# A change to a kernel

A Trainium2 kernel in raw Bass. Each change is traced through the code before it is run; then its result is given, and at the end why.

## The inputs

From the reference program:

~~~python
kernel_name = 'mk_recurrent_d2_jaxref_r8_7bb7ac'
~~~

The reference program's inputs, by name, type and shape:

~~~text
L0_attn_x: float32 [2, 1024, 128]
L0_attn_Wqkv: float32 [128, 384]
L0_attn_bqkv: float32 [384]
L0_attn_Wproj: float32 [128, 128]
L0_attn_bproj: float32 [128]
L0_ffn_norm_gamma: float32 [128]
L0_ffn_slot_norm_gamma: float32 [128]
L0_ffn_slot_embeds: float32 [8, 64, 128]
L0_ffn_w1: float32 [8, 128, 512]
L0_ffn_b1: float32 [8, 512]
L0_ffn_w2: float32 [8, 512, 128]
L0_ffn_b2: float32 [8, 128]
L1_attn_w_qkv: float32 [384, 128]
L1_attn_b_qkv: float32 [384]
L1_attn_w_out: float32 [128, 128]
L1_attn_b_out: float32 [128]
L1_ffn_wg: float32 [128, 16]
L1_ffn_bg: float32 [16]
L1_ffn_w1: float32 [16, 128, 32]
L1_ffn_b1: float32 [16, 32]
L1_ffn_w2: float32 [16, 32, 128]
L1_ffn_b2: float32 [16, 128]
L1_ffn_gamma: float32 [128]
L1_ffn_beta: float32 [128]
~~~

## The kernel

This version passes the check below. Parts that the changes do not touch are left out, as marked.

~~~python
from contextlib import ExitStack
import concourse.bass as bass
import numpy as np
from concourse import mybir
F32 = mybir.dt.float32
BF16 = mybir.dt.bfloat16
I32 = mybir.dt.int32
ALU = mybir.AluOpType
ACT = mybir.ActivationFunctionType
AX = mybir.AxisListType
P = 128
B, T, E = 2, 1024, 128
NT = B * T // P
TB = T // P
H, D = 16, 8
HG = 4
# ... lines 17 to 30 left out
BANK = 512
LN_EPS = 1e-5
NE0, SL0, HID0 = 8, 64, 512
NB0 = NE0 * SL0 // P
HC0 = HID0 // P
NE1, F1 = 16, 32
FC1 = NE1 * F1 // P
CAP = T // 2
QC = 4
QW = T // QC
ROUNDS = 15
ROUTES = 4
BURST_END = (("hid", NE0 - 1), ("hid1", 1, FC1 - 1), ("hid1", 2, FC1 - 1), ("hid1", 3, FC1 - 1))
UNITS, STEP = [], []
for half in range(2):
    first = 4 * half
# ... lines 47 to 56 left out
NU = len(UNITS)
RING = NU // 3
# ... lines 59 to 65 left out
def place(step, head, j):
    first, count = STEP[step][0], STEP[step][1]
    for u in range(first, first + count):
        for piece in UNITS[u]:
            if piece[0] == j and piece[1] == head:
                return u, piece
# ... lines 72 to 95 stand in the diff
    "xr": (0, "", (("POOL", 3.7),)), "vg": (0, "", (("POOL", 0.46),)), "add": (0, "", (("POOL", 2.6),)),
    "store": (0, "", (("SP", 4.0),)), "ldmax": (0, "", (("SP", 1.3),)), "ldexp": (0, "", (("SP", 4.0),)),
# ... lines 98 to 100 left out
def cost(what):
    kind, arg = what[0], what[1:]
# ... lines 103 to 105 left out
    if kind == "exp":
        return COLUMN * BANK, "A", (("ACT", 0.54),)
    if kind == "pv":
        return COLUMN4 * sum(place(arg[1], 0, j)[1][3] for j in STEP[arg[1]][3]), "", ()
# ... lines 110 to 116 stand in the diff
    L, c = (arg + (0, 0))[:2]
# ... lines 118 to 134 stand in the diff
        return [({"left": "high", "middle": "left", "low": "middle"}[kind],) + arg]
# ... lines 136 to 144 stand in the diff
        return [("emb",)]
    if kind == "lt":
        return [("xrT", 2 * (L // NB0) + 1), ("xrT", 2 * (L // NB0)), ("embT",)] + ([("disp", L - 2, 1)] if L >= 2 else [])
# ... lines 148 to 158 stand in the diff
        return [("hid", 2 * L + 1)]
# ... lines 160 to 182 stand in the diff
        return [("routes", ROUTES - 1)]
    if kind == "count":
        return [("total", L - 1)] if L else [("rT",)]
    if kind == "total":
        return [("count", L)]
    if kind == "limit":
        return [("total", ROUNDS - 1)]
# ... lines 190 to 202 stand in the diff
    if kind == "ldexp":
        return [("ldmax", n)] + ([("exp", n - 2, NU - 1)] if n >= 2 else [])
# ... lines 205 to 212 left out
    if kind == "exp":
        unit = n * NU + u - RING
# ... lines 215 to 236 left out
    if kind == "res":
        return [("add", 1, L)]
    return []
def streams():
# ... lines 241 to 266 stand in the diff
    made.append([("shift", n) for n in groups])
    made.append([("exp", n, u) for n in groups for u in range(NU)])
    made.append([("mask", n, s) for n in groups for s in range(NS) if STEP[s][4]])
# ... lines 270 to 277 left out
def schedule():
    rows = streams()
    price, tail, users, follows = {}, {}, {}, {}
    for row in rows:
        for k, what in enumerate(row):
# ... lines 283 to 287 left out
        pe, ring, takers = price[what]
        return pe + sum(us + HOP for _, us in takers) + (LAND if takers and takers[0][0] == "SP" or what[0] == "shift" else 0.0)
    def behind(what):
        pe, ring, takers = price[what]
# ... lines 292 to 294 left out
        return max(ends, default=0.0)
    stack = list(price)
    while stack:
        what = stack[-1]
# ... lines 299 to 305 left out
    clock = dict.fromkeys(ENGINES, 0.0)
    size = {"A": 3, "D": 2}
    rings = {"A": [0.0] * 3, "D": [0.0] * 2}
# ... lines 309 to 315 stand in the diff
            what = row[-1]
            kind = what[0]
            if burst and kind != burst and (kind == "exp" or kind in GELU or kind in ("silu", "es", "lt", "lg")):
# ... lines 319 to 333 stand in the diff
        kind = what[0]
        pe, ring, takers = price[what]
# ... lines 336 to 340 left out
        for engine, us in takers:
# ... lines 342 to 347 left out
        if kind in GELU:
# ... lines 349 to 351 left out
CELL, UNIT, NTH = {}, {}, {}
for what in ORDER:
    if cost(what)[1] == "A":
        CELL[what] = len(CELL)
    elif cost(what)[1] == "D":
        UNIT[what] = len(UNIT)
    NTH[what] = 1 + sum(w[0] == what[0] for w in NTH)
def summed(n, step):
    return n * NS + step + 1
def refine(eng, own, src, guess, work):
    for _ in range(3):
        own.link(eng.tensor_tensor(work, guess, guess, ALU.mult))
        own.link(eng.tensor_tensor(work, work, src, ALU.mult))
        own.link(eng.tensor_scalar(work, work, -0.5, 1.5, ALU.mult, ALU.add))
        own.link(eng.tensor_tensor(guess, guess, work, ALU.mult))
def normalise(eng, src, dst, mv, scale, tiles):
    for t in tiles:
        last = eng.tensor_scalar(dst[:, t, :], src[:, t, :], mv[:, t, 0:1], scale[:, t:t + 1], ALU.subtract, ALU.mult)
    return last
# ... lines 371 to 373 left out
    def link(self, ins):
        self.n += 1
        ins.then_inc(self.sem, 1)
        self.eng.wait_ge(self.sem, self.n)
# ... lines 378 to 380 left out
def block_kernel(nc, a, out):
    ctx = ExitStack()
    with ctx:
        def sb(name, shape, dt=F32):
            return ctx.enter_context(nc.sbuf_tensor(name, shape, dt))
        def sem(name):
            return ctx.enter_context(nc.semaphore(name))
# ... lines 388 to 390 left out
        xn = sb("xn", [P, NT, E])
        xnT = sb("xnT", [P, NT * P])
        rot = sb("rot", [P, 2, T])
        gate = sb("gate", [P, NT, E])
        ident = sb("ident", [P, P])
        identb = sb("identb", [P, P], BF16)
        maskq = sb("maskq", [P, P], BF16)
        stat = sb("stat", [P, 7, 16])
        root = sb("root", [P, 2, 3, NT])
        eroot = sb("eroot", [P, 3, NB0])
        mv = sb("mv", [P, NT, 2])
# ... lines 402 to 404 left out
        wqk = sb("wqk", [P, 2, E])
        wv = sb("wv", [P, E])
        wp = sb("wp", [P, E])
        bqk = sb("bqk", [P, 2])
        bv = sb("bv", [P, 2])
        bpb = sb("bpb", [P, E])
        rope = sb("rope", [P, 2, 2, BANK])
# ... lines 412 to 421 left out
        attT = sb("attT", [P, 2, BANK])
# ... lines 423 to 425 left out
        top = sb("top", [P, 2, HG, TB])
        shift = sb("shift", [P, 2, HG, TB], BF16)
# ... lines 428 to 435 left out
        F = sb("F", [P, 9984])
        xr = F[:, 0:2048].rearrange("p (t e) -> p t e", t=NT)
        dispT = F[:, 2048:4096].rearrange("p (r t) -> p r t", r=2)
        disp = F[:, 4096:6144].rearrange("p (r i c) -> p r i c", r=2, i=TB)
        slotsT = F[:, 6144:7168].rearrange("p (b c) -> p b c", b=B)
# ... lines 441 to 443 left out
        eo = F[:, 8704:9728].rearrange("p (b k d) -> p b k d", b=B, k=NB0)
# ... lines 445 to 448 left out
        combT = F[:, 2048:4096].rearrange("p (r k c) -> p r k c", r=4, k=NB0)
        rw1 = F[:, 0:512]
        rw2 = F[:, 512:1024].rearrange("p (f d) -> p f d", f=FC1)
        spread = F[:, 1024:3072].bitcast(BF16).rearrange("p (q b f c) -> p q b f c", q=QC, b=B, f=FC1)
        rb2 = F[:, 3072:4096].rearrange("p (q b d) -> p q b d", q=QC, b=B)
        gam1 = F[:, 4096:4224]
        bet1 = F[:, 4224:4352]
        blocksum = F[:, 4352:4480]
        before = F[:, 4480:4608]
        bgb = F[:, 4608:4624]
        wg = F[:, 4624:4640]
# ... lines 460 to 464 left out
        taken = F[:, 5176:5432]
        takenb = F[:, 5432:5560].bitcast(BF16)
        hit, greater, equal, prefix, nought = (F[:, 5560 + 256 * n:5816 + 256 * n] for n in range(5))
        sc = [w.rearrange("p (t e) -> p t e", t=NT) for w in (taken, hit, greater, equal, prefix, nought)]
        rhid = F[:, 5560:9656].rearrange("p (s t) -> p s t", s=2 * FC1)
        ps = ctx.enter_context(nc.psum_tensor("ps", [P, 8, BANK], F32))
        def bank(n):
            return ps[:, n, :]
        def quarter(n, k):
            return ps[:, n, P * k:P * k + P]
# ... lines 475 to 477 left out
        s_ident, s_masks, s_rot = sem("identity_in"), sem("masks_in"), sem("rotation_in")
# ... lines 479 to 483 left out
        s_units_full = sem("units_full")
        s_units_read = [sem(f"units_read{s}") for s in range(2)]
        s_cells_full, s_cells_read = sem("cells_full"), sem("cells_read")
        s_stat, s_norm, s_xr = sem("row_moments"), sem("normed"), sem("soft_xr")
        s_embstat, s_emb = sem("slot_moments"), sem("soft_emb")
        s_summed, s_high, s_left, s_middle, s_low = (sem(w) for w in ("summed", "high", "less_high", "middle", "low"))
# ... lines 490 to 495 left out
        s_colmax, s_colsum, s_diag, s_rowmax, s_rsum = sem("column_max"), sem("column_sum"), sem("column_scaled"), sem("row_max"), sem("row_scale")
        s_silu = sem("gate_ready")
        s_logit, s_es, s_route, s_count = sem("logits"), sem("logit_exps"), sem("route"), sem("count")
        s_limit, s_taken, s_lnstat, s_ln = sem("limit"), sem("taken"), sem("z_moments"), sem("z_scaled")
# ... lines 500 to 503 left out
        def _(sp):
# ... lines 505 to 514 left out
            for what in ORDER:
# ... lines 516 to 549 left out
                elif kind == "shift":
                    n, = arg
                    sp.wait_ge(s_cells_read, CELL[what] + 1)
                    for part in range(2):
                        sp.dma_start(qop[KR + part:KR + part + 1, n % 2, :, :],
                                     shiftT[HG * TB * part:HG * TB * part + HG * TB, :]).then_inc(s_shift_in[n % 2], 16)
# ... lines 556 to 568 stand in the diff
                elif kind == "ldwB":
                    last = UNIT["proj", 0, 3]
                    sp.wait_ge(s_units_read[last % 2], last // 2 + 1)
# ... lines 572 to 578 stand in the diff
                        sp.dma_start(dst, a[name]).then_inc(s_f1, 16)
                elif kind == "res":
                    c, = arg
                    b, half = divmod(c, 2)
# ... lines 583 to 587 left out
        def _(pool):
# ... lines 589 to 593 left out
            for what in ORDER:
# ... lines 595 to 601 stand in the diff
                    L, c, n = arg
                    pool.wait_ge(s_summed, NTH["sum", L, c, n])
                    pool.wait_ge(s_high, NTH["high", L, c, n])
                    pool.tensor_tensor(rope[:, 0, n, :], rope[:, 0, n, :], third[:, c % 2, n, 0, :],
                                       ALU.subtract).then_inc(s_left, 1)
                elif kind == "low":
                    L, c, n = arg
                    pool.wait_ge(s_left, NTH["left", L, c, n])
# ... lines 610 to 621 stand in the diff
                    for k in range(NB0):
                        last = pool.tensor_scalar(semb[:, k, :], semb[:, k, :], eroot[:, 1, k:k + 1], None, ALU.mult)
                    own.link(last)
                    pool.tensor_tensor(semb, semb, gam0[:, 1:2, :].to_broadcast([P, NB0, E]), ALU.mult).then_inc(s_emb, 1)
                elif kind == "xr":
# ... lines 627 to 633 stand in the diff
                    pool.tensor_tensor(xr[:, four, :], xr[:, four, :], gam0[:, 0:1, :].to_broadcast([P, 4, E]),
                                       ALU.mult).then_inc(s_xr, 1)
# ... lines 636 to 642 left out
                elif kind == "mask":
                    n, step = arg
                    first, number = STEP[step][0], STEP[step][1]
                    slot = first % RING
# ... lines 647 to 667 left out
                elif kind == "add":
                    L, c = arg
                    four = slice(4 * c, 4 * c + 4)
                    unit = UNIT["proj", L, c]
# ... lines 672 to 675 left out
                elif kind == "diag":
                    u, = arg
                    pool.wait_ge(s_colsum, NTH["diag", u])
# ... lines 679 to 691 stand in the diff
                                    (identb, "identb", s_masks), (maskq, "maskq", s_masks),
                                    (wp, "wp0", s_wB), (bpb, "bpb0", s_wB), (bv, "bv", s_bv)):
                act.dma_start(dst[:], a[name]).then_inc(done, 16)
            for what in ORDER:
                kind, arg = what[0], what[1:]
                at = 4 + CELL.get(what, 0) % 3
# ... lines 698 to 728 left out
                elif kind == "disp":
                    u, half = arg
                    act.wait_ge(s_cells_full, CELL[what] + 1)
                    act.activation(disp[:, u % 2, 4 * half:4 * half + 4, :].rearrange("p i c -> p (i c)"), bank(at), ACT.Copy
# ... lines 733 to 740 stand in the diff
                    act.wait_ge(s_cells_full, CELL[what] + 1)
                    if e >= 4:
                        act.wait_ge(s_units_full, UNIT["eo", (e - 4) // 2] + 1)
# ... lines 744 to 746 left out
                elif kind == "lg":
# ... lines 748 to 753 left out
                    last.then_inc(s_units_read[pair // 2], 1)
                elif kind == "ct":
                    t, = arg
# ... lines 757 to 775 stand in the diff
                    c = arg[1]
                    act.wait_ge(s_cells_full, CELL[what] + 1)
                    act.wait_ge(s_bv, 16)
                    act.activation(attT[:, c % 2, :], bank(at), ACT.Identity, bias=bv[:, arg[0]:arg[0] + 1]).then_inc(s_cells_read, 1)
                elif kind == "es":
                    act.wait_ge(s_logit, 1)
                    act.activation(sc[1], sc[0], ACT.Exp).then_inc(s_es, 1)
                elif kind == "hid1":
# ... lines 784 to 790 stand in the diff
                    n, u = arg
                    act.wait_ge(s_cells_full, CELL[what] + 1)
# ... lines 793 to 814 left out
        def _(dve):
# ... lines 816 to 860 left out
            for what in ORDER:
                kind, arg = what[0], what[1:]
                unit = UNIT.get(what, 0)
                pair = 2 * (unit % 2)
                if kind == "stat":
                    L, c = arg
                    kinds, four = slice(0, 1 if L else 2), slice(4 * c, 4 * c + 4)
# ... lines 868 to 873 left out
                    if L == 0:
                        own.link(dve.reciprocal(root[:, 1, 0, four], root[:, 0, 0, four]))
# ... lines 876 to 901 stand in the diff
                        dve.memset(kop[64:KM, r], 1.0).then_inc(s_ones, 1)
# ... lines 903 to 943 left out
                elif kind == "heads":
                    L, b = arg
                    n = NG * L + GB * b + GB - 1
# ... lines 947 to 961 stand in the diff
                    routes(arg[0])
                elif kind == "rT":
                    dve.wait_ge(s_units_full, unit + 1)
# ... lines 965 to 994 left out
                elif kind == "offs":
                    dve.wait_ge(s_units_full, unit + 1)
                    dve.tensor_scalar(need[:, :], bank(pair)[:, 0:1], -1.0, float(CAP), ALU.mult, ALU.add
                                      ).then_inc(s_units_read[pair // 2], 1)
                    dve.wait_ge(s_units_read[pair // 2], unit // 2 + 1)
                    own.link(dve.scalar_tensor_tensor(equal, prefix, need[:, :], equal, ALU.is_le, ALU.mult))
# ... lines 1001 to 1016 stand in the diff
                elif kind == "max":
# ... lines 1018 to 1022 left out
                    dst = maxes[:, heads:heads + 2]
                    if pattern < 4:
                        src, dst = both, dst[:, :, 4 + pattern, 0]
                    elif pattern < 6:
                        i = 2 + 4 * (pattern - 4)
                        src, dst = both.rearrange("p h (n c) -> p h n c", n=2), dst[:, :, i:i + 2, 1]
# ... lines 1029 to 1041 left out
        def _(pe):
            def mm(out_, lhsT, rhs, first=True, last=True):
                return pe.matmul(out_, lhsT, rhs, start=first, stop=last)
            for what in ORDER:
                kind, arg = what[0], what[1:]
                cell, unit = CELL.get(what, 0), UNIT.get(what, 0)
                at, pair = 4 + cell % 3, 2 * (unit % 2)
                if what in CELL:
                    wait(pe, s_cells_read, cell - 2)
                if what in UNIT:
                    wait(pe, s_units_read[unit % 2], unit // 2)
# ... lines 1053 to 1059 stand in the diff
                elif kind == "v":
                    L, c = arg
                    pe.wait_ge(s_cells_read, CELL["xT", L, c] + 1)
                    pe.wait_ge(s_wA, 48 * (L + 1))
                    for k in range(4):
                        t = 4 * c + k
# ... lines 1066 to 1077 stand in the diff
                    for k in range(4):
                        last = pe.transpose(quarter(at, k), xr[:, 4 * c + k, :], ident[:, :])
                    last.then_inc(s_cells_full, 1)
                elif kind == "embT":
                    pe.wait_ge(s_emb, 1)
                    for k in range(NB0):
                        last = pe.transpose(quarter(at, k), semb[:, k, :], ident[:, :])
                    last.then_inc(s_cells_full, 1)
                elif kind == "lt":
# ... lines 1087 to 1091 left out
                elif kind == "disp":
                    u, half = arg
                    pe.wait_ge(s_diag, NTH["diag", u])
                    for k in range(4):
                        i = 4 * half + k
# ... lines 1097 to 1110 stand in the diff
                    last.then_inc(s_cells_full, 1)
                elif kind == "eo":
                    k, = arg
                    pe.wait_ge(s_cells_read, CELL["hid", 2 * k + 1] + 1)
                    for b in range(B):
                        for c in range(HC0):
                            for e in (2 * k, 2 * k + 1):
                                low = SL0 * (e % 2)
# ... lines 1119 to 1129 left out
                elif kind == "ct":
                    t, = arg
                    exped = UNIT["lg", t // 2]
                    pe.wait_ge(s_units_read[exped % 2], exped // 2 + 1)
                    for k in range(NB0):
# ... lines 1135 to 1149 stand in the diff
                    pe.wait_ge(s_heads, NTH["heads", L, c // 2])
# ... lines 1151 to 1154 left out
                elif kind == "proj":
                    L, c = arg
                    pe.wait_ge(s_wB, 32 * (L + 1))
                    pe.wait_ge(s_cells_read, CELL["attT", L, c] + 1)
                    for k in range(4):
# ... lines 1160 to 1169 stand in the diff
                    flat = two_banks(pair).rearrange("p n c -> p (n c)")
                    for i in range(TB):
# ... lines 1172 to 1181 left out
                elif kind == "hid1":
# ... lines 1183 to 1185 left out
                    mm(bank(at), rw1[:, P * f:P * f + P], xnT[:, BANK * c:BANK * c + BANK], True, False)
                    for j in range(2):
# ... lines 1188 to 1202 stand in the diff
                    pe.wait_ge(s_mload[r], 32 * (n // 2 + 1))
                    pe.wait_ge(s_masks, 32)
# ... lines 1205 to 1264 left out
    row = np.arange(P)
# ... lines 1266 to 1270 left out
    unit = np.arange(P)
# ... lines 1272 to 1275 left out
    unit = 1 << np.arange(2 * ROUNDS - 2, -1, -2)
# ... lines 1277 to 1281 left out
    for L in range(2):
# ... lines 1283 to 1307 left out
    rb2 = np.zeros((QC, B, NE1, QC, B, E), np.float32)
# ... lines 1309 to 1328 left out
~~~

## The check

Each version is built for the chip and then run in the instruction-level simulator with its race detector on. The run must end, and the outputs must be finite and agree with the reference within bounds. A version can fail by a data race, a semaphore race, a deadlock, NaN or inf, wrong values, a read of memory that it has not written, or a refusal by the build. The simulator fills memory that was never written with NaN and refuses most reads of bytes that still belong to an earlier tile.

## Change 1, to the kernel above

~~~diff
--- before.py
+++ after.py
@@ -72,24 +72,24 @@
 def summed_steps(unit):
     n, u = divmod(unit, NU)
     return n * NS + next(k for k in range(NS) if u < STEP[k][0] + STEP[k][1]) + 1
-HOP, TILING, COLUMN, COLUMN4, LAND = 0.2, 0.1, 0.000425, 0.0017, 4.0
+HOP, TILING, COLUMN, COLUMN4, LAND, SLACK = 0.2, 0.1, 0.000425, 0.0017, 4.0, 0.0
 ENGINES = ("PE", "ACT", "DVE", "POOL", "SP")
 GELU = ("hid", "hid1")
 COST = {
-    "xT": (0.46, "A", (("ACT", 0.6),)), "v": (0.9, "A", (("ACT", 0.6),)), "qk": (1.75, "D", (("DVE", 4.5),)),
+    "xT": (0.46, "A", (("ACT", 0.6),)), "v": (0.9, "A", (("ACT", 0.6),)), "qk": (0.88, "D", (("DVE", 2.25),)),
     "xrT": (0.46, "A", (("ACT", 0.6),)), "embT": (0.46, "A", (("ACT", 0.6),)),
     "lt": (1.75, "D", (("DVE", 1.25), ("ACT", 1.3))), "disp": (0.46, "A", (("ACT", 0.6),)),
-    "slot": (1.88, "A", (("ACT", 0.3),)), "hid": (1.04, "A", (("ACT", 1.5),)), "eo": (1.7, "D", (("DVE", 0.43),)),
+    "slot": (0.92, "A", (("ACT", 0.25),)), "hid": (1.04, "A", (("ACT", 1.5),)), "eo": (1.7, "D", (("DVE", 0.43),)),
     "lg": (1.72, "D", (("DVE", 1.25), ("ACT", 1.8))), "ct": (0.49, "A", (("ACT", 0.6),)),
-    "mix": (3.68, "A", (("ACT", 1.5),)), "attT": (0.5, "A", (("ACT", 0.6),)), "proj": (0.95, "D", (("DVE", 0.7),)),
-    "wg": (3.5, "D", (("DVE", 1.7),)), "rT": (0.9, "D", (("DVE", 1.7),)), "total": (0.25, "D", (("DVE", 0.9),)),
+    "mix": (0.92, "A", (("ACT", 0.37),)), "attT": (0.5, "A", (("ACT", 0.6),)), "proj": (0.95, "D", (("DVE", 0.7),)),
+    "wg": (0.9, "D", (("DVE", 0.3),)), "logit": (0, "", (("DVE", 0.9),)), "rT": (0.9, "D", (("DVE", 1.7),)), "total": (0.25, "D", (("DVE", 0.9),)),
     "offs": (0.5, "D", (("DVE", 1.7),)), "hid1": (1.08, "A", (("ACT", 0.7),)),
-    "z": (4.47, "D", (("DVE", 0.7),)), "shift": (0.15, "A", (("ACT", 0.3),)), "out": (0.48, "A", (("ACT", 0.3),)),
+    "z": (1.12, "D", (("DVE", 0.3),)), "shift": (0.15, "A", (("ACT", 0.3),)), "out": (0.48, "A", (("ACT", 0.3),)),
     "stat": (0, "", (("DVE", 2.8),)), "embstat": (0, "", (("DVE", 9.5),)),
     "emb": (0, "", (("POOL", 6.0),)),
     "diag": (0, "", (("DVE", 0.2), ("POOL", 2.0))), "rs": (0, "", (("DVE", 0.2),)), "heads": (0, "", (("DVE", 1.0), ("POOL", 2.0))),
     "routes": (0, "", (("DVE", 2.3),)), "count": (0, "", (("DVE", 1.7),)), "limit": (0, "", (("DVE", 2.2),)),
-    "lnstat": (0, "", (("DVE", 2.8),)), "ln": (0, "", (("POOL", 8.2),)), "top": (0, "", (("DVE", 0.3), ("POOL", 0.5))),
+    "lnstat": (0, "", (("DVE", 2.8),)), "lnroot": (0, "", (("POOL", 2.4),)), "ln": (0, "", (("POOL", 1.6),)), "top": (0, "", (("DVE", 0.3), ("POOL", 0.5))),
     "high": (0, "", (("ACT", 0.63),)), "middle": (0, "", (("ACT", 0.63),)), "silu": (0, "", (("ACT", 3.7),)),
     "es": (0, "", (("ACT", 0.4),)), "pvout": (0, "", (("ACT", 0.6),)),
     "sum": (0, "", (("POOL", 1.27),)), "left": (0, "", (("POOL", 1.16),)), "low": (0, "", (("POOL", 1.16),)),
@@ -110,7 +110,9 @@
     if kind == "mask":
         return 0, "", (("POOL", 0.16 * STEP[arg[1]][1] * len(STEP[arg[1]][4])),)
     if kind == "norm":
-        return 0, "", (("POOL", 5.5) if arg[0] else ("DVE", 4.0),)
+        return 0, "", (("POOL", 0.8) if arg[0] else ("DVE", 0.42),)
+    if kind == "root":
+        return 0, "", (("POOL", 2.4) if arg[0] else ("DVE", 2.3),)
     return COST[kind]
 def needs(what):
     kind, arg = what[0], what[1:]
@@ -118,17 +120,19 @@
     n, u = L, c
     if kind == "stat":
         return [("add", 0, c)] if L else []
+    if kind == "root":
+        return [("stat", L, c)]
     if kind == "norm":
-        return [("stat", L, c)]
+        return [("root", L, c)]
     if kind == "xT":
-        return [("norm", L, c)]
+        return [("norm", L, c, 3)]
     if kind == "v":
         return [("xT", L, c)] + ([("vg", 4 * (c // 2) + 3), ("ldwA",)] if L else [])
     if kind == "qk":
         before = (L, c - 1) if c else (L - 1, 3)
-        return [("v", L, c)] + ([("low",) + before + (n,) for n in range(2)] if before[0] >= 0 else [])
+        return [("v", L, c)] + ([("low",) + before + (arg[2],)] if before[0] >= 0 else [])
     if kind == "sum":
-        return [("qk", L, c)]
+        return [("qk",) + arg]
     if kind == "high":
         return [("sum",) + arg] + ([("store", L, c - 2)] if c >= 2 else [("store", 0, c + 2)] if L else [])
     if kind in ("left", "middle", "low"):
@@ -136,9 +140,9 @@
     if kind == "store":
         return [("low", L, c, 0), ("low", L, c, 1)]
     if kind == "xr":
-        return [("norm", 0, L)]
+        return [("norm", 0, L, 3)]
     if kind == "xrT":
-        return [("xr", L), ("qk", 0, L)]
+        return [("xr", L), ("qk", 0, L, 1)]
     if kind == "emb":
         return [("embstat",)]
     if kind == "embT":
@@ -148,11 +152,11 @@
     if kind == "diag":
         return [("lt", L)] + ([("disp", L - 2, 1)] if L >= 2 else [])
     if kind == "disp":
-        return [("diag", L)] + ([("slot", L - 2)] if L >= 2 else [])
+        return [("diag", L)] + ([("slot", L - 2, 1)] if L >= 2 else [])
     if kind == "slot":
         return [("disp", L, 1)]
     if kind == "ldw":
-        return [("slot", B * NB0 - 1)] + ([("eo", (L - 4) // 2)] if L >= 4 else [])
+        return [("slot", B * NB0 - 1, 1)] + ([("eo", (L - 4) // 2)] if L >= 4 else [])
     if kind == "hid":
         return [("ldw", L)] + ([("eo", (L - 4) // 2)] if L >= 4 else [])
     if kind == "eo":
@@ -160,23 +164,25 @@
     if kind == "lg":
         return [("eo", NB0 - 1)] + ([("ct", 2 * L - 3)] if L >= 2 else [])
     if kind == "ct":
-        return [("lg", L // 2)] + ([("mix", L // 4 - 1)] if L >= 4 else [])
+        return [("lg", L // 2)] + ([("mix", L - 4)] if L >= 4 else [])
     if kind == "rs":
         return [("lg", 2 * L + 1)]
     if kind == "mix":
-        return [("rs", L), ("ct", 4 * L + 3)]
+        return [("rs", L // 4), ("ct", L)]
     if kind == "silu":
-        return [("ln", 2 * c), ("ln", 2 * c + 1)] if L else [("mix", 2 * c + 1)]
+        return [("ln", 2 * c, 3), ("ln", 2 * c + 1, 3)] if L else [("mix", TB * c + TB - 1)]
     if kind == "ldwA":
-        return [("qk", 0, 3)]
+        return [("qk", 0, 3, 1)]
     if kind == "ldwB":
         return [("proj", 0, 3)]
     if kind == "ldf1":
-        return [("mix", 3)]
+        return [("mix", NT - 1)]
     if kind == "wg":
-        return [("xT", 1, c) for c in range(4)] + [("ldf1",)]
+        return [("xT", 1, L), ("ldf1",)]
+    if kind == "logit":
+        return [("wg", 3)]
     if kind == "es":
-        return [("wg",)]
+        return [("logit",)]
     if kind == "routes":
         return [("routes", L - 1)] if L else [("es",)]
     if kind == "rT":
@@ -190,13 +196,15 @@
     if kind == "offs":
         return [("limit",)]
     if kind == "hid1":
-        return [("offs",)] + ([("z", L - 2)] if L >= 2 else [])
+        return [("offs",)] + ([("z", L - 2, 3)] if L >= 2 else [])
     if kind == "z":
         return [("hid1", L, FC1 - 1)]
     if kind == "lnstat":
-        return [("z", L)]
+        return [("z", L, 3)]
+    if kind == "lnroot":
+        return [("lnstat", L)]
     if kind == "ln":
-        return [("lnstat", L)]
+        return [("lnroot", L)]
     if kind == "ldmax":
         return [("store", n // NG, 2 * (n // GB % 2) + 1), ("store", n // NG, 2 * (n // GB % 2))] + (
             [("max", n - 2, NM - 1)] if n >= 2 else [])
@@ -241,26 +249,29 @@
     made = []
     for L in range(2):
         for c in range(4):
-            made.append([("stat", L, c), ("norm", L, c), ("xT", L, c), ("v", L, c), ("qk", L, c)])
+            made.append([("stat", L, c), ("root", L, c)] + [("norm", L, c, k) for k in range(4)] + [
+                ("xT", L, c), ("v", L, c), ("qk", L, c, 0), ("qk", L, c, 1)])
             made += [[(kind, L, c, n) for kind in ("sum", "high", "left", "middle", "low")] for n in range(2)]
         made.append([("store", L, c) for c in range(4)])
     made += [[("xr", c), ("xrT", c)] for c in range(4)]
     made.append([("embstat",), ("emb",), ("embT",)])
     made.append([("lt", u) for u in range(B * NB0)])
     made.append([("diag", u) for u in range(B * NB0)])
-    made.append([w for u in range(B * NB0) for w in (("disp", u, 0), ("disp", u, 1), ("slot", u))])
+    made.append([w for u in range(B * NB0) for w in (("disp", u, 0), ("disp", u, 1), ("slot", u, 0), ("slot", u, 1))])
     made.append([("ldw", e) for e in range(NE0)])
     made.append([("hid", e) for e in range(NE0)])
     made.append([("eo", k) for k in range(NB0)])
     made.append([("lg", p) for p in range(NT // 2)])
     made.append([("ct", t) for t in range(NT)])
-    made.append([w for m in range(4) for w in (("rs", m), ("mix", m))])
+    made.append([("rs", m) for m in range(4)])
+    made.append([("mix", t) for t in range(NT)])
     made.append([("silu", L, b) for L in range(2) for b in range(B)])
     made += [[("ldwA",)], [("ldwB",)], [("ldf1",)]]
-    made.append([("wg",), ("es",)] + [("routes", n) for n in range(ROUTES)] + [("rT",)] + [
+    made.append([("wg", c) for c in range(4)] + [("logit",), ("es",)] + [("routes", n) for n in range(ROUTES)] + [("rT",)] + [
         w for k in range(ROUNDS) for w in (("count", k), ("total", k))] + [("limit",), ("offs",)])
     made.append([("hid1", c, f) for c in range(4) for f in range(FC1)])
-    made += [[("z", c), ("lnstat", c), ("ln", c)] for c in range(4)]
+    made.append([("z", c, k) for c in range(4) for k in range(4)])
+    made += [[("lnstat", c), ("lnroot", c)] + [("ln", c, k) for k in range(4)] for c in range(4)]
     groups = range(2 * NG)
     made += [[("ldmax", n) for n in groups], [("ldexp", n) for n in groups], [("vg", n) for n in groups]]
     made.append([w for n in groups for w in [("max", n, u) for u in range(NM)] + [("top", n)]])
@@ -309,7 +320,7 @@
     waiting = [row[::-1] for row in rows]
     tiling, burst = None, None
     while any(waiting):
-        ready, placed = [], None
+        ready = []
         for row in waiting:
             if not row or any(w not in done for w in needs(row[-1])):
                 continue
@@ -319,15 +330,19 @@
                 continue
             pe, ring, takers = price[what]
             at = max([done[w] + HOP for w in needs(what)], default=0.0)
-            if not pe and at <= max(clock["PE"], clock[takers[0][0]]):
-                placed = (at, what, row)
-                break
             if ring:
                 at = max(at, rings[ring][-size[ring]] + HOP)
             ready.append((at, what, row))
-        if placed is None:
-            now = [r for r in ready if r[0] <= clock["PE"] and price[r[1]][0]]
-            placed = max(now, key=lambda r: tail[r[1]]) if now else min(ready, key=lambda r: (r[0], -tail[r[1]]))
+        now = [r for r in ready if r[0] <= clock["PE"]]
+        idle = [r for r in now if not price[r[1]][0] and clock[price[r[1]][2][0][0]] <= clock["PE"] + SLACK]
+        turn = max(now, key=lambda r: tail[r[1]], default=None)
+        fed = [r for r in now if price[r[1]][0]]
+        if idle:
+            placed = max(idle, key=lambda r: tail[r[1]])
+        elif turn:
+            placed = turn if not fed or not price[turn[1]][0] else max(fed, key=lambda r: tail[r[1]])
+        else:
+            placed = min(ready, key=lambda r: (r[0], -tail[r[1]]))
         at, what, row = placed
         row.pop()
         order.append(what)
@@ -556,13 +571,13 @@
                 elif kind == "ldw":
                     e, = arg
                     if e < 4:
-                        sp.wait_ge(s_cells_full, CELL["slot", B * NB0 - 1] + 1)
+                        sp.wait_ge(s_cells_full, CELL["slot", B * NB0 - 1, 1] + 1)
                     else:
                         sp.wait_ge(s_units_full, UNIT["eo", (e - 4) // 2] + 1)
                     sp.dma_start(w1s[:, e % 4, :], a["w1_0"][:, e, :]).then_inc(s_we[e % 4], 16)
                     sp.dma_start(w2s[:, e % 4], a["w2_0"][:, e]).then_inc(s_we[e % 4], 16)
                 elif kind == "ldwA":
-                    last = UNIT["qk", 0, 3]
+                    last = UNIT["qk", 0, 3, 1]
                     sp.wait_ge(s_units_read[last % 2], last // 2 + 1)
                     for dst, name in ((wqk, "wqk1"), (wv, "wv1"), (bqk, "bqk1")):
                         sp.dma_start(dst[:], a[name]).then_inc(s_wA, 16)
@@ -572,7 +587,7 @@
                     for dst, name in ((wp, "wp1"), (bpb, "bpb1")):
                         sp.dma_start(dst[:], a[name]).then_inc(s_wB, 16)
                 elif kind == "ldf1":
-                    sp.wait_ge(s_cells_read, CELL["mix", 3] + 1)
+                    sp.wait_ge(s_cells_read, CELL["mix", NT - 1] + 1)
                     for dst, name in ((wg, "wg"), (bgb, "bgb"), (rw1, "rw1"), (rw2, "rw2"), (rb1, "rb1"), (rb2, "rb2"),
                                       (gam1, "gam1"), (bet1, "bet1"), (blocksum, "blocksum"), (before, "before"),
                                       (rank, "rank"), (steps, "steps"), (spread, "spread")):
@@ -595,7 +610,7 @@
                 kind, arg = what[0], what[1:]
                 if kind == "sum":
                     L, c, n = arg
-                    unit = UNIT["qk", L, c]
+                    unit = UNIT["qk", L, c, n]
                     pool.wait_ge(s_units_read[unit % 2], unit // 2 + 1)
                     pool.tensor_tensor(rope[:, 0, n, :], rope[:, 0, n, :], rope[:, 1, n, :], ALU.add).then_inc(s_summed, 1)
                 elif kind == "left":
@@ -610,12 +625,13 @@
                     pool.wait_ge(s_middle, NTH["middle", L, c, n])
                     pool.tensor_tensor(third[:, c % 2, n, 2, :], rope[:, 0, n, :], third[:, c % 2, n, 1, :],
                                        ALU.subtract).then_inc(s_low, 1)
+                elif kind == "root" and arg[0]:
+                    L, c = arg
+                    pool.wait_ge(s_stat, NTH["stat", L, c])
+                    refine(pool, own, *(root[:, 0, n, 4 * c:4 * c + 4] for n in range(3)))
                 elif kind == "norm" and arg[0]:
-                    L, c = arg
-                    four = slice(4 * c, 4 * c + 4)
-                    pool.wait_ge(s_stat, NTH["stat", L, c])
-                    refine(pool, own, *(root[:, 0, n, four] for n in range(3)))
-                    normalise(pool, x, xn, mv, root[:, 0, 1, :], range(4 * c, 4 * c + 4)).then_inc(s_norm, 1)
+                    L, c, k = arg
+                    normalise(pool, x, xn, mv, root[:, 0, 1, :], range(4 * c + k, 4 * c + k + 1)).then_inc(s_norm, 1)
                 elif kind == "emb":
                     pool.wait_ge(s_embstat, 1)
                     refine(pool, own, *(eroot[:, n, :] for n in range(3)))
@@ -627,7 +643,7 @@
                     c, = arg
                     four = slice(4 * c, 4 * c + 4)
                     pool.wait_ge(s_f0, 48)
-                    pool.wait_ge(s_norm, NTH["norm", 0, c])
+                    pool.wait_ge(s_norm, NTH["norm", 0, c, 3])
                     for t in range(4 * c, 4 * c + 4):
                         last = pool.tensor_scalar(xr[:, t, :], xn[:, t, :], root[:, 1, 1, t:t + 1], None, ALU.mult)
                     own.link(last)
@@ -679,13 +695,15 @@
                     pool.tensor_scalar(dispT[:, u % 2, :], dispT[:, u % 2, :], stat[:, 3, u:u + 1], None, ALU.mult
                                        ).then_inc(s_diag, 1)
                 elif kind == "ln":
+                    c, k = arg
+                    t = 4 * c + k
+                    own.link(normalise(pool, gate, gate, mv, root[:, 0, 1, :], range(t, t + 1)))
+                    own.link(pool.tensor_tensor(gate[:, t, :], gate[:, t, :], gam1, ALU.mult))
+                    pool.tensor_tensor(gate[:, t, :], gate[:, t, :], bet1, ALU.add).then_inc(s_ln, 1)
+                elif kind == "lnroot":
                     c, = arg
-                    four = gate[:, 4 * c:4 * c + 4, :]
                     pool.wait_ge(s_lnstat, NTH["lnstat", c])
                     refine(pool, own, *(root[:, 0, n, 4 * c:4 * c + 4] for n in range(3)))
-                    own.link(normalise(pool, gate, gate, mv, root[:, 0, 1, :], range(4 * c, 4 * c + 4)))
-                    own.link(pool.tensor_tensor(four, four, gam1.unsqueeze(1).to_broadcast([P, 4, E]), ALU.mult))
-                    pool.tensor_tensor(four, four, bet1.unsqueeze(1).to_broadcast([P, 4, E]), ALU.add).then_inc(s_ln, 1)
         @block.scalar
         def _(act):
             for dst, name, done in ((ident, "ident", s_ident), (wqk, "wqk0", s_wA), (wv, "wv0", s_wA), (bqk, "bqk0", s_wA),
@@ -733,8 +751,9 @@
                                    ).then_inc(s_cells_read, 1)
                 elif kind == "slot":
                     b, k = divmod(arg[0], NB0)
+                    first = P * k + SL0 * arg[1]
                     act.wait_ge(s_cells_full, CELL[what] + 1)
-                    act.activation(slotsT[:, b, P * k:P * k + P], quarter(at, 0), ACT.Copy).then_inc(s_cells_read, 1)
+                    act.activation(slotsT[:, b, first:first + SL0], bank(at)[:, 0:SL0], ACT.Copy).then_inc(s_cells_read, 1)
                 elif kind == "hid":
                     e, = arg
                     act.wait_ge(s_f0, 48)
@@ -757,19 +776,16 @@
                     act.wait_ge(s_cells_full, CELL[what] + 1)
                     act.activation(combT[:, t % 4].rearrange("p k c -> p (k c)"), bank(at), ACT.Copy).then_inc(s_cells_read, 1)
                 elif kind == "mix":
-                    m, = arg
-                    act.wait_ge(s_rsum, NTH["rs", m])
+                    t, = arg
+                    act.wait_ge(s_rsum, NTH["rs", t // 4])
                     act.wait_ge(s_cells_full, CELL[what] + 1)
-                    for k in range(4):
-                        t = 4 * m + k
-                        last = act.activation(gate[:, t, :], quarter(at, k), ACT.Copy, scale=stat[:, 4, t:t + 1])
-                    last.then_inc(s_cells_read, 1)
+                    act.activation(gate[:, t, :], quarter(at, 0), ACT.Copy, scale=stat[:, 4, t:t + 1]).then_inc(s_cells_read, 1)
                 elif kind == "silu":
                     L, b = arg
                     if L:
-                        act.wait_ge(s_ln, max(NTH["ln", 2 * b], NTH["ln", 2 * b + 1]))
+                        act.wait_ge(s_ln, max(NTH["ln", 2 * b, 3], NTH["ln", 2 * b + 1, 3]))
                     else:
-                        act.wait_ge(s_cells_read, CELL["mix", 2 * b + 1] + 1)
+                        act.wait_ge(s_cells_read, CELL["mix", TB * b + TB - 1] + 1)
                     eight = gate[:, TB * b:TB * b + TB, :]
                     act.activation(eight, eight, ACT.Silu).then_inc(s_silu, 1)
                 elif kind == "attT":
@@ -784,7 +800,7 @@
                     c, f = arg
                     act.wait_ge(s_cells_full, CELL[what] + 1)
                     if c >= 2:
-                        act.wait_ge(s_units_full, UNIT["z", c - 2] + 1)
+                        act.wait_ge(s_units_full, UNIT["z", c - 2, 3] + 1)
                     act.activation(rhid[:, FC1 * (c % 2) + f, :], bank(at), ACT.Gelu, bias=rb1[:, f:f + 1]
                                    ).then_inc(s_cells_read, 1)
                 elif kind == "exp":
@@ -876,26 +892,26 @@
                         own.link(dve.tensor_tensor(root[:, 1, 0, four], root[:, 1, 0, four], mv[:, four, 1], ALU.mult))
                         own.link(dve.tensor_scalar(root[:, 1, 0, four], root[:, 1, 0, four], 1e-24 / E, None, ALU.max))
                     guess(root[:, kinds, 1, four], root[:, kinds, 0, four]).then_inc(s_stat, 1)
-                elif kind == "norm" and arg[0] == 0:
+                elif kind == "root" and arg[0] == 0:
                     L, c = arg
                     four = slice(4 * c, 4 * c + 4)
                     dve.wait_ge(s_stat, NTH["stat", L, c])
                     refine(dve, own, *(root[:, :, n, four] for n in range(3)))
-                    normalise(dve, x, xn, mv, root[:, 0, 1, :], range(4 * c, 4 * c + 4)).then_inc(s_norm, 1)
+                elif kind == "norm" and arg[0] == 0:
+                    L, c, k = arg
+                    normalise(dve, x, xn, mv, root[:, 0, 1, :], range(4 * c + k, 4 * c + k + 1)).then_inc(s_norm, 1)
                 elif kind == "qk":
-                    L, c = arg
+                    L, c, n = arg
                     dve.wait_ge(s_units_full, unit + 1)
                     dve.wait_ge(s_rot, 16)
+                    if L or c:
+                        dve.wait_ge(s_low, NTH[("low", L, c - 1, n) if c else ("low", 0, 3, n)])
                     half = P // 2
                     span = slice(BANK * (c % 2), BANK * (c % 2) + BANK)
-                    for n in range(2):
-                        if L or c:
-                            dve.wait_ge(s_low, NTH[("low", L, c - 1, n) if c else ("low", 0, 3, n)])
-                        dve.scalar_tensor_tensor(rope[:, 0, n, :], bank(pair + n), bqk[:, n:n + 1], rot[:, 0, span],
-                                                 ALU.add, ALU.mult)
-                        for src, dst in ((slice(half, P), slice(0, half)), (slice(0, half), slice(half, P))):
-                            last = dve.scalar_tensor_tensor(rope[dst, 1, n, :], ps[src, pair + n, :], bqk[src, n:n + 1],
-                                                            rot[src, 1, span], ALU.add, ALU.mult)
+                    dve.scalar_tensor_tensor(rope[:, 0, n, :], bank(pair), bqk[:, n:n + 1], rot[:, 0, span], ALU.add, ALU.mult)
+                    for src, dst in ((slice(half, P), slice(0, half)), (slice(0, half), slice(half, P))):
+                        last = dve.scalar_tensor_tensor(rope[dst, 1, n, :], ps[src, pair, :], bqk[src, n:n + 1],
+                                                        rot[src, 1, span], ALU.add, ALU.mult)
                     last.then_inc(s_units_read[pair // 2], 1)
                 elif kind == "embstat":
                     for r in range(2):
@@ -947,15 +963,17 @@
                     dve.wait_ge(s_cells_read, CELL["out", n, 1] + 1)
                     dve.reciprocal(rden[:, :, :, :], raw[:, :, :, :, D]).then_inc(s_rden, 1)
                 elif kind == "wg":
-                    logit, row = sc[0], stat[:, 6, :]
-                    wide = [P, NT, NE1]
+                    c, = arg
                     dve.wait_ge(s_units_full, unit + 1)
-                    ins = dve.tensor_tensor(logit, bank(pair)[:, 0:NT * NE1].rearrange("p (t e) -> p t e", t=NT),
-                                            bgb.unsqueeze(1).to_broadcast(wide), ALU.add)
-                    ins.then_inc(s_units_read[pair // 2], 1)
-                    dve.wait_ge(s_units_read[pair // 2], unit // 2 + 1)
-                    own.link(dve.tensor_reduce(row, logit, AX.X, ALU.max))
-                    dve.tensor_tensor(logit, logit, row.unsqueeze(2).to_broadcast(wide), ALU.subtract).then_inc(s_logit, 1)
+                    dve.tensor_tensor(sc[0][:, 4 * c:4 * c + 4, :], bank(pair)[:, 0:4 * NE1].rearrange("p (t e) -> p t e", t=4),
+                                      bgb.unsqueeze(1).to_broadcast([P, 4, NE1]), ALU.add).then_inc(s_units_read[pair // 2], 1)
+                elif kind == "logit":
+                    row = stat[:, 6, :]
+                    for c in range(4):
+                        made = UNIT["wg", c]
+                        dve.wait_ge(s_units_read[made % 2], made // 2 + 1)
+                    own.link(dve.tensor_reduce(row, sc[0], AX.X, ALU.max))
+                    dve.tensor_tensor(sc[0], sc[0], row.unsqueeze(2).to_broadcast([P, NT, NE1]), ALU.subtract).then_inc(s_logit, 1)
                 elif kind == "routes":
                     if arg[0] == 0:
                         dve.wait_ge(s_es, 1)
@@ -1001,16 +1019,15 @@
                     own.link(dve.tensor_tensor(taken, greater, equal, ALU.add))
                     dve.tensor_scalar(takenb, taken, -1.0, None, ALU.add).then_inc(s_taken, 1)
                 elif kind == "z":
-                    c, = arg
+                    t = 4 * arg[0] + arg[1]
                     dve.wait_ge(s_units_full, unit + 1)
-                    dve.tensor_tensor(gate[:, 4 * c:4 * c + 4, :], xn[:, 4 * c:4 * c + 4, :],
-                                      bank(pair).rearrange("p (t e) -> p t e", t=4), ALU.add
-                                      ).then_inc(s_units_read[pair // 2], 1)
+                    dve.tensor_tensor(gate[:, t, :], xn[:, t, :], quarter(pair, 0), ALU.add).then_inc(s_units_read[pair // 2], 1)
                 elif kind == "lnstat":
                     c, = arg
-                    made = UNIT["z", c]
                     four = slice(4 * c, 4 * c + 4)
-                    dve.wait_ge(s_units_read[made % 2], made // 2 + 1)
+                    for k in range(4):
+                        made = UNIT["z", c, k]
+                        dve.wait_ge(s_units_read[made % 2], made // 2 + 1)
                     moments(gate, bnst, mv, range(4 * c, 4 * c + 4))
                     own.link(dve.tensor_scalar(root[:, 0, 0, four], mv[:, four, 1], LN_EPS, None, ALU.add))
                     guess(root[:, 0, 1, four], root[:, 0, 0, four]).then_inc(s_lnstat, 1)
@@ -1053,7 +1070,7 @@
                 if kind == "xT":
                     L, c = arg
                     pe.wait_ge(s_ident, 16)
-                    pe.wait_ge(s_norm, NTH["norm", L, c])
+                    pe.wait_ge(s_norm, NTH["norm", L, c, 3])
                     for k in range(4):
                         last = pe.transpose(quarter(at, k), xn[:, 4 * c + k, :], ident[:, :])
                     last.then_inc(s_cells_full, 1)
@@ -1066,12 +1083,10 @@
                         last = mm(quarter(at, k), xnT[:, P * t:P * t + P], wv[:, :])
                     last.then_inc(s_cells_full, 1)
                 elif kind == "qk":
-                    L, c = arg
+                    L, c, n = arg
                     pe.wait_ge(s_cells_read, CELL["xT", L, c] + 1)
                     pe.wait_ge(s_wA, 48 * (L + 1))
-                    for n in range(2):
-                        last = mm(bank(pair + n), wqk[:, n, :], xnT[:, BANK * c:BANK * c + BANK])
-                    last.then_inc(s_units_full, 1)
+                    mm(bank(pair), wqk[:, n, :], xnT[:, BANK * c:BANK * c + BANK]).then_inc(s_units_full, 1)
                 elif kind == "xrT":
                     c, = arg
                     pe.wait_ge(s_xr, NTH["xr", c])
@@ -1097,14 +1112,15 @@
                         last = pe.transpose(quarter(at, k), dispT[:, u % 2, P * i:P * i + P], ident[:, :])
                     last.then_inc(s_cells_full, 1)
                 elif kind == "slot":
-                    u, = arg
+                    u, half = arg
                     pe.wait_ge(s_cells_read, CELL["disp", u, 1] + 1)
                     for i in range(TB):
-                        last = mm(quarter(at, 0), xr[:, u // NB0 * TB + i, :], disp[:, u % 2, i, :], i == 0, i == TB - 1)
+                        last = mm(bank(at)[:, 0:SL0], xr[:, u // NB0 * TB + i, :], disp[:, u % 2, i, SL0 * half:SL0 * half + SL0],
+                                  i == 0, i == TB - 1)
                     last.then_inc(s_cells_full, 1)
                 elif kind == "hid":
                     e, = arg
-                    pe.wait_ge(s_cells_read, CELL["slot", B * NB0 - 1] + 1)
+                    pe.wait_ge(s_cells_read, CELL["slot", B * NB0 - 1, 1] + 1)
                     pe.wait_ge(s_we[e % 4], 32 * (e // 4 + 1))
                     for c in range(HC0):
                         last = mm(quarter(at, c), w1s[:, e % 4, P * c:P * c + P], slotsT[:, :, SL0 * e:SL0 * e + SL0])
@@ -1135,15 +1151,13 @@
                         last = pe.transpose(quarter(at, k), comb[:, t // 2 % 2, t % 2, P * k:P * k + P], ident[:, :])
                     last.then_inc(s_cells_full, 1)
                 elif kind == "mix":
-                    m, = arg
+                    t, = arg
                     for k in range(NB0):
                         made = UNIT["eo", k]
                         pe.wait_ge(s_units_read[made % 2], made // 2 + 1)
-                    pe.wait_ge(s_cells_read, CELL["ct", 4 * m + 3] + 1)
-                    for j in range(4):
-                        t = 4 * m + j
-                        for k in range(NB0):
-                            last = mm(quarter(at, j), combT[:, t % 4, k, :], eo[:, t // TB, k, :], k == 0, k == NB0 - 1)
+                    pe.wait_ge(s_cells_read, CELL["ct", t] + 1)
+                    for k in range(NB0):
+                        last = mm(quarter(at, 0), combT[:, t % 4, k, :], eo[:, t // TB, k, :], k == 0, k == NB0 - 1)
                     last.then_inc(s_cells_full, 1)
                 elif kind == "attT":
                     L, c = arg
@@ -1160,10 +1174,12 @@
                         last = mm(quarter(pair, k), attT[:, c % 2, P * k:P * k + P], wp[:, :])
                     last.then_inc(s_units_full, 1)
                 elif kind == "wg":
-                    pe.wait_ge(s_cells_read, max(CELL["xT", 1, c] for c in range(4)) + 1)
+                    c, = arg
+                    pe.wait_ge(s_cells_read, CELL["xT", 1, c] + 1)
                     pe.wait_ge(s_f1, 16 * 13)
-                    for t in range(NT):
-                        last = mm(bank(pair)[:, NE1 * t:NE1 * t + NE1], xnT[:, P * t:P * t + P], wg)
+                    for k in range(4):
+                        t = 4 * c + k
+                        last = mm(bank(pair)[:, NE1 * k:NE1 * k + NE1], xnT[:, P * t:P * t + P], wg)
                     last.then_inc(s_units_full, 1)
                 elif kind == "rT":
                     pe.wait_ge(s_route, 1)
@@ -1188,15 +1204,13 @@
                         last = mm(bank(at)[:, QW * j:QW * j + QW], spread[:, 2 * (c % 2) + j, c // 2, f, :], takenb, False, j == 1)
                     last.then_inc(s_cells_full, 1)
                 elif kind == "z":
-                    c, = arg
+                    c, k = arg
                     pe.wait_ge(s_cells_read, CELL["hid1", c, FC1 - 1] + 1)
-                    for k in range(4):
-                        b, i = divmod(4 * c + k, TB)
-                        for f in range(FC1):
-                            mm(quarter(pair, k), rhid[:, FC1 * (c % 2) + f, P * k:P * k + P], rw2[:, f, :], f == 0, False)
-                        q, half = divmod(i, 2)
-                        last = mm(quarter(pair, k), taken[:, P * half:P * half + P], rb2[:, q, b, :], False, True)
-                    last.then_inc(s_units_full, 1)
+                    b, i = divmod(4 * c + k, TB)
+                    for f in range(FC1):
+                        mm(quarter(pair, 0), rhid[:, FC1 * (c % 2) + f, P * k:P * k + P], rw2[:, f, :], f == 0, False)
+                    q, half = divmod(i, 2)
+                    mm(quarter(pair, 0), taken[:, P * half:P * half + P], rb2[:, q, b, :], False, True).then_inc(s_units_full, 1)
                 elif kind == "max":
                     n, u = arg
                     r, heads, pieces, diagonal = n % 2, (2 * (u % 2), 2 * (u % 2) + 1), PATTERN[u // 2], u // 2 >= 7
~~~

### Trace

1. Hunks in order.
 - Cost tables and SLACK: scheduler prices only. `root`, `logit` and `lnroot` become kinds.
 - `needs`: `norm` gains k; `qk` gains n; `slot` gains a half; `mix` is per tile; `wg` per c; `z` and `ln` per (c,k).
 - `streams`: matching rows; `rs` leaves the `mix` row.
 - `schedule`: a new choice among ready items.
 - SP: `ldw`, `ldwA` and `ldf1` waits are renamed.
 - Pool: `sum`, `root`, `norm`, `xr`, `ln`, `lnroot`; semaphores s_norm, s_ln.
 - ACT: `slot`, `mix`, `silu`, `hid1`; buffers slotsT, gate, rhid; s_cells_read.
 - DVE: `root`, `norm`, `qk`, `wg`, `logit`, `z`, `lnstat`; rope, sc[0], gate; s_units_read.
 - PE: `xT`, `qk`, `slot`, `hid`, `mix`, `wg`, `z`; banks 4..6 for cells, bank `pair` for units.

2. Scheduler. Can it raise or loop? `idle` indexes `price[..][2][0][0]` only for zero-PE kinds, and those printed have a taker; the old code indexed `takers[0][0]` for the same class. `turn` is None only with empty `now`, and then `min(ready, ...)` decides. Each pass pops one item. Could `ready` be empty in a burst? During `hid`, `hid(4)` needs `ldw(4)`, which needs `eo(0)`, and `eo` is not a blocked kind. During `hid1`, `hid1(2,0)` needs `z(0,3)`, also not blocked. The order remains topological over `needs`.

3. Dependency cycles. `ct(4)` needs `mix(0)`, which needs `rs(0)` and `ct(0)`; `rs(0)` needs `lg(1)`, which has no `ct` need as L<2. `lg(3)` needs `ct(3)`. `ct(15)` needs `mix(11)`, which needs `rs(2)`, hence `lg(5)`, hence `ct(7)`. No cycle. All engines walk one ORDER, and the printed waits name earlier items, so no printed wait can close a ring.

4. s_norm. `NTH` counts by kind over ORDER. Rows of different c may interleave: could `NTH["norm",0,0,3]` be reached with one of its tiles absent? It counts every earlier norm, and k=0,1,2 precede k=3 in the row. For L=0 all increments come from DVE, in queue order, 16 in all. Pool gives 17 to 32. Could a Pool increment meet a wait of 16 or less? `norm(1,c)` follows `stat(1,c)`, then `add(0,c)`, whose gating comes from `mix`; every `mix` waits for eo, whose hid waits for all slots, fed by all four `xr`, each waiting for its L=0 norm. Ordered.

5. `root` apart from `norm`. `refine` ends in `own.link(...)`, which makes the same engine wait on its own semaphore, and the norm tiles follow on that engine. This matters because the Trainium skill's VectorE page says the drain does not make a same-engine read-after-write safe. The link supplies the wait. Pool L=1: `root` waits s_stat, then links; the norms read mv and root[:,0,1] afterwards. `xr` reads root[:,1,1], ordered by s_norm of k=3, issued after the refine. Could `lnstat` rewrite mv and root under a Pool norm? It follows z, hid1, wg and xT, and xT waits on s_norm.

6. `qk` per n. PE writes bank(pair) only, with s_units_read[unit%2] ≥ unit//2 first. DVE reads bank(pair) and `ps[src, pair, :]`: the right bank. Rope reuse: `dve.wait_ge(s_low, NTH[("low", L, c - 1, n) if c else ("low", 0, 3, n)])`, with no wait for (0,0). Each n touches only rope[:, :, n]; low(n) is the end of the sum, high, left, middle chain on that n. NTH counts both n in Pool order, so the count includes that low itself. For (1,0,1) it waits for low(0,3,1), and `needs` has it through `before = (0,3)`. `sum` waits on UNIT[qk,L,c,n], incremented by the last of three DVE writes. A later unit of that parity cannot start before this one is read, so the count is unambiguous.

7. Weight reload. `ldwA` waits on qk(0,3,1). Is qk(0,3,0) finished? It precedes in the row, on PE and on DVE. The earlier c are behind low. wv: `v(0,3)` precedes on PE. `xrT` needs qk(0,c,1), so PE has finished reading xnT before ACT may overwrite it.

8. `slot` halves. For u=7, half=1: b=1, k=3, first=384+64=448, columns 448:512 of slotsT's 512. The rhs is disp columns 64:128, output bank(at)[:,0:64]; the two halves cover the old 128. disp(u) needs slot(u-2,1), which precedes it on PE, so the ACT overwrite after s_cells_full is ordered. hid and ldw(e<4) wait on slot(7,1), the last of the row.

9. `mix` per tile. Does ACT `ct(4)` overwrite combT[0] while mix(0) reads it? ct(4) needs mix(0), so mix(0) is before ct(4)'s transposes on PE; the tensor page says matmuls complete in program order, and ACT waits on ct(4)'s s_cells_full. mix(t) waits on CELL[ct,t]. Scale stat[:,4,t] waits on rs t//4. silu(0,b) waits on mix 7 or 15, last of its batch, and `ldf1` waits for mix 15, so spread and rb2 do not land on a live combT.

10. `wg` and `logit`. wg(c) writes sc[0][:,4c:4c+4,:] from 64 PSUM columns; four tiles of 16 logits each. sc[0] is F 5176:5432, over old disp; its readers, the slots, precede mix 15 and `ldf1`, and PE's wait of s_f1 ≥ 208 precedes DVE's s_units_full. `logit` waits on all four units before the reduce, links, subtracts, and increments s_logit once for `es`. The locals `logit` and `wide` are gone; whether unprinted DVE lines use them is not visible.

11. `z`. One bank, one group: four rw2 products with start on f=0, then rb2 with stop. c=3,k=3: t=15, i=7, q=3, half=1, in range. DVE reads quarter(pair,0). `hid1` of c≥2 waits on UNIT[z,c-2,3], and the single z row places k=0..3 in order, so rhid is free. `lnstat` waits on all four units before `moments`.

12. `ln`. lnroot waits s_lnstat and links refine; each ln links subtract-scale and gamma, then increments s_ln on the beta add. gam1 is [P,E], matching gate[:,t,:]. silu(1,b) waits for the larger count of the two k=3 items, covering eight tiles. All operands are SBUF, legal for Pool.

13. Weighing. The riskiest new access is the ACT write of combT[t%4] against mix(t-4), closed by `[("mix", L - 4)]` with PE order and s_cells_full. Next is rope reuse per n, closed by the s_low wait. No fault follows from the printed lines; what remains is an unseen line using a renamed key or removed local. The forecast is a pass.

Verdict before the run: it passes the check (chance of passing: 86 in 100).

### Result

The version failed with a data race.

~~~text
RaceCondition: Single-core race (core 0)
READ(ident) without proper synchronization with prior op WRITE(ident) that updates identity_in to 16, but this READ only waited on identity_in >= 0. The prior op is SDMA packets on HWDGE queue of Activation (qActDynamicHW) engines 0,1,2,3,4,5,6,7,8,9,10,11,12,13,14,15 (#0 on engine 0).
Prior Instruction I-1360 : ACT DMACopy out=[dt.float32@ident_set:[[128, 128], [1, 128]]] in=[dt.float32@in_ident_set:[[128, 128], [1, 128]]] queue=qActDynamicHW mode=Copy oob_is_err=True cce_op=AluOpType.bypass single_packet=False ant_dge_precooked=True  update:S[identity_in]+=16
Current Instruction I-5240 :  PE Matmult wait:S[soft_emb]>=1 out=[dt.float32@ps_set+2048:[[4096, 128], [1, 128]]] in=[dt.float32@ident_set:[[128, 128], [1, 128]], dt.float32@F_set+7168:[[9984, 128], [1, 128]]] start_tensor_calc=True stop_tensor_calc=True is_transpose=True tile_size=(128, 128) tile_position=(0, 0) 
~~~

## Trying a fix

The message names a DMA on the Activation queue that fills ident and raises identity_in (s_ident) to 16, and a PE transpose that waits only on soft_emb (s_emb) >= 1 before reading ident. That is the `embT` branch: `pe.wait_ge(s_emb, 1)`, then transposes of semb. The printed wait on s_ident stands in `xT`. In ORDER, `embT` needs only `emb`, and no `needs` entry puts an `xT` before it. The changed choice in `schedule`, `idle` and `turn` with their longest tails, with the new prices, can take `embT` first; PE then stands at identity_in >= 0. `embT` must carry its own wait. That serves any order and keeps the new scheduler. Among the other printed ident users, `xrT` follows `qk(0,c,1)` and hence `xT`, while `disp` and `ct` follow `embT`.

~~~diff
--- before.py
+++ after.py
@@ -1095,4 +1095,5 @@
                     last.then_inc(s_cells_full, 1)
                 elif kind == "embT":
+                    pe.wait_ge(s_ident, 16)
                     pe.wait_ge(s_emb, 1)
                     for k in range(NB0):
~~~

PE now waits for identity_in 16, the full increment of the one printed load of ident, before its first `embT` transpose; everything later on PE inherits it. The load waits on nothing in the printed lines, so no deadlock arises, and no count or space changes. The remaining risk is another load or buffer that left-out lines guarded only through the old order, hidden because the run stopped here. A pass is the likelier outcome. Chance of passing: 77 in 100.

The patched version passed the check.

The run confirms that one wait on `s_ident` ahead of the `embT` transposes satisfies the check under the new order, and that no further fault showed there; nothing was run on a chip. The patch cures the fault. It keeps the whole change and gives up only an `embT` start before `ident` has landed, which was never safe. A wait before PE's item loop would serve equally.

## Why change 1 failed

The Trainium skill's DMA page gives the rule: data has landed only at the full semaphore count, so PE must be ordered after that count by its first read of `ident`. Before the change the old chooser took pe-free items in row order: `norm(0,0)` followed `stat(0,1)`, ahead of `embstat`, so an `xT` led on PE. On a chip nothing orders the pair; the DMA is issued early, so actual harm is unlikely, not run.

The trace in hindsight. Step 2 is where it went wrong: it ended at "The order remains topological over `needs`" and treated the scheduler rewrite as only a question of crashes and cycles. That assumes every reader states its cross-engine waits or has them through `needs`, although a reader may lean on an earlier item of the same queue. No step visited `embT`, since its lines carry no change mark.

Running the new chooser by hand would have shown it. PE's clock starts at 0, and `stat(0,c)` and `embstat`, without needs, are ready at 0, while `root(0,0)` is ready no sooner than 2.8 + 0.2 = 3.0. So `now` takes the four stats and `embstat` first: 4 × 2.8 + 9.5 = 20.7 µs of DVE by the price table. The roots add 4 × 2.3, reaching about 29.9 before the norms, and `emb` ends on Pool by about 26.9, so `embT` is ready before any `xT`. The lines that advance the clocks are left out, so these figures take each item to end its price after its start; the message, with PE at identity_in >= 0, agrees with the order they give.

Step 13 weighed only the new accesses, and its "No fault follows from the printed lines" is false: the `embT` lines and the new chooser are printed. Steps 6 and 9, on the reuse of `rope` and `combT`, hold.

To carry over. When a change alters how a generated instruction order is chosen, look for each load whose wait stands in some of its readers but not in all, and run the new chooser's first picks to see whether another reader on that engine now comes first.
